# A change to a kernel

A Trainium2 kernel in raw Bass. Each change is traced through the code before it is run; then its result is given, and at the end why.

## The inputs

From the reference program:

~~~python
kernel_name = 'mk_early_fusion_embed_d1_tok_img256_r4_3d9cda'
~~~

The reference program's inputs, by name, type and shape:

~~~text
x: float32 [8, 3, 224, 224]
x_txt: int32 [8, 77]
L0_tok_ln1_g: float32 [192]
L0_tok_ln1_b: float32 [192]
L0_tok_W1: float32 [192, 64]
L0_tok_b1: float32 [64]
L0_tok_ln2_g: float32 [64]
L0_tok_ln2_b: float32 [64]
L0_tok_Wp1: float32 [64, 64]
L0_tok_bp1: float32 [64]
L0_tok_lnp_g: float32 [64]
L0_tok_lnp_b: float32 [64]
L0_tok_Wp2: float32 [64, 64]
L0_tok_bp2: float32 [64]
L0_txt_tables: float32 [18, 1025, 64]
L0_attn_ln_gamma: float32 [64]
L0_attn_ln_beta: float32 [64]
L0_attn_W_qkv: float32 [768, 64]
L0_attn_W_gate: float32 [256, 64]
L0_attn_b_gate: float32 [256]
L0_attn_W_final: float32 [64, 256]
L0_attn_b_final: float32 [64]
L0_ffn_attention_mask: float32 [8, 1, 1, 1024]
L0_ffn_wr: float32 [64, 1]
L0_ffn_br: float32 [1]
L0_ffn_w1: float32 [64, 256]
L0_ffn_b1: float32 [256]
L0_ffn_w2: float32 [256, 64]
L0_ffn_b2: float32 [64]
~~~

## The kernel

This version passes the check below. Parts that the changes do not touch are left out, as marked.

~~~python
from contextlib import ExitStack
import numpy as np
import concourse.bass as bass
from concourse import mybir
from concourse.alu_op_type import AluOpType as ALU
F32 = mybir.dt.float32
BF16 = mybir.dt.bfloat16
I32 = mybir.dt.int32
ACT = mybir.ActivationFunctionType
AX = mybir.AxisListType
RMAX = bass.bass_isa.ReduceOp.max
B = 8
C, HW, PS = 3, 224, 8
GR = HW // PS
NI = GR * GR
L = 77
NU = NI + L
SEQ = 3 * NI + L
T = 7
PI, PT = NI // T, L // T
P = PI + PT
QW = GR // T
D = 64
FD = C * PS * PS
FC = FD // 2
H, DH = 8, 32
HQ = 4
INNER = H * DH
HID = 4 * D
EPS = 1e-5
SIZES = range(3, 21)
NS = len(SIZES)
TBL = 1024
PRIME = 31
SEL = int(0.5 * SEQ) - 1
KP = 96
BANK = 512
W4 = 4 * P
SLOTS = 3
# ... lines 40 to 49 stand in the diff
        for h in range(HQ):
            at = (s, h)
            names += [f"s{s}.{h}"]
            names += (FFN_JOBS.get(at, []) if prev else []) + OWN_JOBS.get(at, []) + (NEXT_JOBS.get(at, []) if nxt else [])
    return names
BODIES = {
    "prologue": ["W5", "W6", "P1", "P2", "W7", "P3", "A4", "W1", "W2", "A5", "W3", "W4", "A6", "A7",
                 "A1", "A2", "A8", "A9", "q0", "k0", "v0", "A3"],
    "first": body_jobs(True, False),
    "steady": body_jobs(True, True),
    "last": body_jobs(False, True),
    "epilogue": [j for s in sorted(FFN_JOBS) for j in FFN_JOBS[s]],
}
def slots_of(body):
    at = [(n - len(BODIES[body])) % SLOTS for n in range(len(BODIES[body]))]
    return {name: (at[n], at[:n].count(at[n])) for n, name in enumerate(BODIES[body])}
def in_slot(body, slot):
    return sum(k == slot for k, _ in slots_of(body).values())
def uses_before(body, slot, b):
    n = 0
    if body == "prologue":
        return n
    n += in_slot("prologue", slot)
    if body == "first":
        return n
    n += in_slot("first", slot)
    if body == "steady":
        return (b - 1) * in_slot("steady", slot) + n
    n += (B - 2) * in_slot("steady", slot)
    if body == "last":
        return n
    return n + in_slot("last", slot)
def build(nc, x, x_txt, p, out):
    ctx = ExitStack()
    with ctx:
# ... lines 85 to 92 left out
        before = sb("before", [128, P])
# ... lines 94 to 125 left out
        patches = sb("patches", [PI, C, PS, T * PS])
        pn_flat = sb("pn_flat", [128, T * FD])
        pn = pn_flat[0:PI, :].rearrange("p (t f) -> p t f", t=T)
# ... lines 129 to 146 left out
        qs = [sb(f"qs{g}", [128, HQ, 2, NU], BF16) for g in range(2)]
        ks = [sb(f"ks{g}", [128, HQ, 2, NU], BF16) for g in range(2)]
        v = [sb(f"v{g}", [P, T, HQ * DH]) for g in range(2)]
        gate = [sb(f"gate{g}", [128, NU]) for g in range(2)]
        e_flat = sb("e_flat", [128, 2 * HQ * NU])
        e = e_flat[0:P, :].rearrange("p (r h t q) -> p r h t q", r=2, h=HQ, t=T)
# ... lines 153 to 159 left out
        negmax = sb("negmax", [P, 2, HQ])
        s_all = sb("s_all", [P, 2, HQ])
        s_txt = sb("s_txt", [P, 2, HQ])
        den = sb("den", [P, 2, HQ])
        rden = sb("rden", [P, 2, HQ])
        vs = sb("vs", [P, 2, HQ, DH])
# ... lines 166 to 221 left out
        placed = [sem(f"head{h}_placed") for h in range(HQ)]
# ... lines 223 to 243 left out
        def wait_placed(eng, quads):
            for h in range(HQ):
# ... lines 246 to 248 left out
        class Job:
            def __init__(self, body, name, b):
                self.k, turn = slots_of(body)[name]
                self.n = uses_before(body, self.k, b) + turn
                self.tile = slot[self.k]
            def wait_free(self, pe):
                wait(pe, drained[self.k], self.n)
            def wait_filled(self, eng):
                eng.wait_ge(filled[self.k], self.n + 1)
            def wait_drained(self, eng):
                eng.wait_ge(drained[self.k], self.n + 1)
            def fill(self, ins):
                ins.then_inc(filled[self.k], 1)
            def drain(self, ins):
                ins.then_inc(drained[self.k], 1)
# ... lines 264 to 277 left out
        def run(eng, iteration, prologue, epilogue):
# ... lines 279 to 282 left out
            iteration("last", B - 1, False, True)
# ... lines 284 to 294 left out
        def _(sp):
            def load(dst, src, s, elements=False):
                sp.dma_start(dst, src, allow_slow_non_contiguous=elements).then_inc(s, 16)
            def load_patches(b):
                for q in range(QW):
                    for c in range(C):
                        load(patches[q:PI:QW, c, :, :],
# ... lines 302 to 348 left out
            def place_quad(g, turn):
                for ready, side, r in ((q_top_ready, 0, 0), (k_top_ready, 1, 2), (q_mid_ready, 0, 1), (k_mid_ready, 1, 3)):
                    sp.wait_ge(ready, turn + 1)
                    for h in range(HQ):
# ... lines 353 to 355 left out
                for h in range(HQ):
                    for side, r in ((0, 2), (0, 3), (1, 0), (1, 1)):
                        place(g, side, h, r)
            def place_text(b):
                sp.wait_ge(text_ready, b + 1)
                for t in range(T):
                    load(h_all[PI:P, b, t, :], text[t:L:T, :], text_placed)
            def store(b):
                for c in range(3):
                    sp.wait_ge(out_ready, 3 * b + c + 1)
                    n = P if c == 2 else PI
# ... lines 367 to 389 left out
        def _(pool):
# ... lines 391 to 407 left out
            step(pool.affine_select(out=images[:, :], in_=images[:, :], compare_op=ALU.is_gt, fill=0.0,
                                     base=PI, pattern=[[0, P]], channel_multiplier=-1))
            step(pool.affine_select(out=v_weight[:, :], in_=v_weight[:, :], compare_op=ALU.is_gt, fill=0.5,
                                     base=PI, pattern=[[0, 1]], channel_multiplier=-1))
            step(pool.affine_select(out=copies[:, :], in_=copies[:, :], compare_op=ALU.is_gt, fill=1.0,
                                     base=PI, pattern=[[0, 1]], channel_multiplier=-1))
# ... lines 414 to 418 left out
            def gather(b, sizes):
                pool.wait_ge(ids_now_ready, b + 1)
                settle(pool)
                for n in sizes:
                    pool.indirect_dma_start(
                        out=rows[:, n, :], out_offset=None,
                        in_=p["L0_txt_tables"].rearrange("n r d -> (n r) d"),
                        in_offset=bass.IndirectOffsetOnAxis(ap=ids_now[:, n:n + 1], axis=0)).then_inc(rows_in, 16)
            def find_rstd(k, b, parts):
                pool.wait_ge(var_ready[k], b + 1)
                settle(pool)
                chain(pool.tensor_scalar(ve[k][0:parts, :], mv[k][0:parts, :, 1], EPS, None, ALU.add))
# ... lines 431 to 439 left out
            def make_hub(b):
                pool.wait_ge(u_ready, b + 1)
                chain(pool.tensor_tensor(h_all[:, b, :, :], h_all[:, b, :, :], u[:, :, :], ALU.add))
                chain.sync()
                pool.tensor_tensor(h_all[:, b, :, :], h_all[:, b, :, :],
                                   bf_rep[0:P, :].unsqueeze(1).to_broadcast([P, T, D]), ALU.add).then_inc(hub_ready, 1)
# ... lines 446 to 451 left out
            def make_base(b):
                pool.wait_ge(w_ready, b + 1)
                wait(pool, out_ready, 3 * b)
                pool.tensor_tensor(base[:, :, :], h2[:, :, :], w[:, :, :], ALU.add).then_inc(base_ready, 1)
            def gelu_arg(body, c, g):
# ... lines 457 to 459 left out
                chain(pool.tensor_scalar(hT[g][:, :], hT[g][:, :], 0.044715, 1.0, ALU.mult, ALU.add))
# ... lines 461 to 466 left out
            def finish(body, c, b):
                pool.wait_ge(take_ready, b + 1)
                Job(body, "C5", c).wait_drained(pool)
                wait(pool, stored, 48 * b)
                for k in range(3):
# ... lines 472 to 478 left out
                    pool.tensor_tensor(o_c[k][:, :, :], o_c[k][:, :, :], base[:, :, :], ALU.add).then_inc(out_ready, 1)
            def prologue():
                find_rstd("p", 0, PI).then_inc(rstd_ready, 1)
                gather(0, range(0, 8))
                finish_norm("x", 0, x2, PI, x_normed)
                gather(0, range(8, NS))
                finish_norm("y", 0, y2, PI, y_normed)
                find_rstd("p", 1, PI).then_inc(rstd_ready, 1)
# ... lines 487 to 491 left out
            def iteration(body, b, nxt, prev):
                chain.restart()
                if nxt:
                    finish_norm("x", b + 1, x2, PI, x_normed)
# ... lines 496 to 501 left out
                if nxt:
                    finish_norm("y", b + 1, y2, PI, y_normed)
                if prev:
                    make_base(b - 1)
                if nxt:
                    find_rstd("p", b + 2, PI).then_inc(rstd_ready, 1)
# ... lines 508 to 531 left out
        def _(act):
# ... lines 533 to 581 left out
            def evict_patches(body, name, b, k):
                evict(body, name, b, pnT[0:FC, k, :], FC, PI)
            def silu_in(body, b):
                j = Job(body, "A6", b)
                j.wait_filled(act)
                j.drain(fold(lambda o, i: act.activation(o, i, ACT.Identity, scale=col[0:D, 2:3], bias=col[0:D, 3:4]),
                             zT[:, :], j.tile, D, PI))
# ... lines 589 to 591 left out
            def evict_tokens(body, b, dst_b):
                j = Job(body, "A7", b)
                j.wait_filled(act)
                j.drain(copy(h_all[0:PI, dst_b, :, :], j.tile[0:PI, 0:T * D].rearrange("p (t d) -> p t d", t=T)))
            def evict_embedded(body, name, c):
                j = Job(body, name, c)
                j.wait_filled(act)
                j.drain(copy(x2[0:PI, :, :], j.tile[0:PI, 0:T * D].rearrange("p (t d) -> p t d", t=T)))
# ... lines 600 to 617 left out
            def evict_values(body, b, g):
                j = Job(body, f"v{g}", b)
                j.wait_filled(act)
                j.drain(act.activation(v[g][:, :, :], j.tile[0:P, 0:T * HQ * DH].rearrange("p (t n) -> p t n", t=T),
                                       ACT.Copy, scale=v_weight[0:P, :]))
            def gates(body, b, g):
                j = Job(body, f"g{g}", b)
                j.wait_filled(act)
                j.drain(act.activation(gate[g][:, :], j.tile[:, 0:NU], ACT.Tanh, scale=0.5))
            def exp_scores(body, b, s, h):
                j = Job(body, f"s{s}.{h}", b)
                act.wait_ge(negmax_ready, (b * STEPS + s) * HQ + h + 1)
# ... lines 630 to 639 left out
            def evict_route(body, c, b):
                j = Job(body, "C2", c)
                j.wait_filled(act)
                wait(act, cand_ready, b)
                j.drain(copy(route[:, :], j.tile[0:P, 0:NU]))
            def evict_counts(body, c):
                j = Job(body, "C7", c)
                j.wait_filled(act)
                j.drain(copy(route[0:1, :], j.tile[0:1, 0:NU]))
            def prologue():
                fill_rows()
                token_weights()
                evict_patches("prologue", "P1", 0, 0)
                evict_patches("prologue", "P2", 0, 1)
                evict_embedded("prologue", "P3", 0)
                evict("prologue", "A4", 0, x2T[0:D, :], D, PI)
# ... lines 656 to 660 left out
                evict_tokens("prologue", 0, 0)
                evict_patches("prologue", "A1", 0, 0)
                evict_patches("prologue", "A2", 0, 1)
                evict("prologue", "A8", 0, uT[0:D, :], D, P)
                evict("prologue", "A9", 0, nT[0:D, :], D, P)
                evict_query_key("prologue", 0, "q", 0, 0)
                top_part("prologue", 0, "q", 0)
                evict_query_key("prologue", 0, "k", 0, 0)
                mid_part("q", 0)
                top_part("prologue", 0, "k", 0)
                mid_part("k", 0)
                evict_values("prologue", 0, 0)
                evict_embedded("prologue", "A3", 0)
            def iteration(body, b, nxt, prev):
                chain.restart()
                for s in range(STEPS):
                    for h in range(HQ):
                        at = (s, h)
                        exp_scores(body, b, s, h)
                        if at == (0, 1):
                            evict_query_key(body, b, "q", 1, 2 * b + 1)
                        if at == (0, 3):
                            top_part(body, b, "q", 1)
                        if at == (1, 0):
                            evict_query_key(body, b, "k", 1, 2 * b + 1)
                        if at == (1, 1):
                            top_part(body, b, "k", 1)
                        if at == (2, 1):
# ... lines 689 to 706 stand in the diff
                            if at == (7, 1):
                                gelu_tanh(b - 1, 0)
                            if at == (8, 1):
                                gelu_tanh(b - 1, 1)
                            if at == (8, 3):
                                evict_counts(body, b)
                        if nxt:
                            if at == (2, 0):
                                evict(body, "A4", b, x2T[0:D, :], D, PI)
                            if at == (2, 3):
                                evict_embedded(body, "A5", b)
                            if at == (4, 3):
                                silu_in(body, b)
                            if at == (5, 0):
                                silu_tanh(body, b)
                            if at == (6, 0):
                                evict_tokens(body, b, b + 1)
                            if at == (8, 0):
                                evict(body, "A8", b, uT[0:D, :], D, P)
                            if at == (8, 2):
                                evict(body, "A9", b, nT[0:D, :], D, P)
                            if at == (9, 1):
                                evict_query_key(body, b, "q", 0, 2 * b + 2)
                            if at == (9, 2):
                                top_part(body, b, "q", 0)
                            if at == (9, 3):
                                evict_query_key(body, b, "k", 0, 2 * b + 2)
                            if at == (10, 0):
# ... lines 735 to 749 stand in the diff
                evict(body, "C1", b, wT[0:D, :], D, P)
                evict_route(body, b, b)
                gelu_z(body, b, 0, 2 * b + 2)
                gelu_z(body, b, 1, 2 * b + 2)
                gelu_tanh(b, 0)
                gelu_tanh(b, 1)
                evict_counts(body, b)
            run(act, iteration, prologue, epilogue)
        @block.vector
        def _(dve):
            chain = Chain(dve, "dve_chain")
            def stats(k, src, parts, tiles=range(T)):
                for t in tiles:
                    chain(dve.bn_stats(st[k][0:parts, t, :], src(t)))
            def moments(k, b, parts):
                chain.sync()
                for t in range(T):
                    ins = dve.bn_aggr(mv[k][0:parts, t, :], st[k][0:parts, t, :])
                    if t < T - 1:
                        chain(ins)
                ins.then_inc(var_ready[k], 1)
            def center(k, b, dst, src, parts):
                moments(k, b, parts)
                chain.sync()
                dve.wait_ge(var_ready[k], b + 1)
                dve.tensor_tensor(dst[0:parts, :, :], src, mv[k][0:parts, :, 0:1].to_broadcast([parts, T, D]),
                                  ALU.subtract).then_inc(centered[k], 1)
            patch_tile = lambda t: patches[:, :, :, PS * t:PS * t + PS].rearrange("p c y x -> p (c y) x")
            def patch_stats(b, tiles):
                dve.wait_ge(patches_in, 16 * QW * C * (b + 1))
                stats("p", patch_tile, PI, tiles)
            def patch_norm(b, tiles):
                dve.wait_ge(rstd_ready, b + 1)
                for t in tiles:
                    ins = dve.tensor_scalar(pn[:, t, :].rearrange("p (f x) -> p f x", x=PS), patch_tile(t),
                                            mv["p"][0:PI, t, 0:1], rstd["p"][0:PI, t:t + 1], ALU.subtract, ALU.mult)
                    if t < T - 1:
                        chain(ins)
                    else:
                        ins.then_inc(patches_normed, 1)
            def embedded_stats(k, name, b):
                dve.wait_ge(embedded[name[1]], b + 1)
                stats(k, lambda t: x2[0:PI, t, :], PI)
            def embedded_center(k, b):
                center(k, b, x2, x2[0:PI, :, :], PI)
            def silu_product(b):
                dve.wait_ge(silu_in_ready, b + 1)
                dve.scalar_tensor_tensor(out=x3T[0:D, :], in0=x3T[0:D, :], scalar=1.0, in1=zT[:, :],
                                         op0=ALU.add, op1=ALU.mult).then_inc(silu_ready, 1)
            def pick_ids(b):
                wait(dve, rows_in, 16 * NS * b)
                dve.tensor_copy(ids_now[:, :], ids[:, :, b]).then_inc(ids_now_ready, 1)
            def sum_text(b):
                dve.wait_ge(rows_in, 16 * NS * (b + 1))
                wait(dve, text_placed, 16 * T * b)
                chain(dve.tensor_reduce(out=text[:, :], in_=rows[:, :, :].rearrange("p n d -> p d n"), axis=AX.X, op=ALU.add))
                chain.sync()
                dve.tensor_scalar(text[:, :], text[:, :], 1.0 / (NS + 1), None, ALU.mult).then_inc(text_ready, 1)
            def u_stats(body, c, b):
                Job(body, "A7", c).wait_drained(dve)
                dve.wait_ge(text_placed, 16 * T * (b + 1))
                wait(dve, hub_ready, b)
                stats("u", lambda t: h_all[:, b, t, :], P)
            def u_center(b):
                center("u", b, u, h_all[:, b, :, :], P)
            def n_stats(b):
                dve.wait_ge(u_ready, b + 1)
                stats("n", lambda t: u[:, t, :], P)
            def n_center(b):
                center("n", b, n2, u[:, :, :], P)
            def rests(k, turn):
                parts, top_ready, rest_ready = {"q": (qparts, q_top_ready, q_rest_ready),
                                                "k": (kparts, k_top_ready, k_rest_ready)}[k]
                dve.wait_ge(top_ready, turn + 1)
                dve.tensor_tensor(rest[k][:, :], rest[k][:, :], parts[:, 0, :], ALU.subtract).then_inc(rest_ready, 1)
            def maximum(body, b, s, h):
                j = Job(body, f"s{s}.{h}", b)
# ... lines 827 to 838 stand in the diff
                chain(dve.scalar_tensor_tensor(out=den[:, r, :], in0=s_all[:, r, :], scalar=1.5, in1=s_txt[:, r, :],
                                               op0=ALU.mult, op1=ALU.subtract))
            def reciprocals(s):
                chain.sync()
                chain(dve.reciprocal(rden[:, s % 2, :], den[:, s % 2, :]))
            def scale_values(s):
                g, t, r = s // T, s % T, s % 2
                chain.sync()
                dve.tensor_tensor(vs[:, r, :, :], v[g][:, t, :].rearrange("p (h d) -> p h d", h=HQ),
                                  rden[:, r, :].unsqueeze(2).to_broadcast([P, HQ, DH]), ALU.mult).then_inc(vs_ready, 1)
            def gate_output(b, g):
                dve.wait_ge(av_done, b * STEPS + T * (g + 1))
                dve.scalar_tensor_tensor(out=og[g][:, :], in0=gate[g][:, :], scalar=1.0, in1=o_acc[:, 0:NU],
                                         op0=ALU.add, op1=ALU.mult).then_inc(o_drained, 1)
            def add_residual(body, c, b):
                j = Job(body, "F", c)
                j.wait_filled(dve)
                dve.wait_ge(hub_ready, b + 1)
                wait(dve, base_ready, b)
                j.drain(dve.tensor_tensor(h2[:, :, :], j.tile[0:P, 0:T * D].rearrange("p (t d) -> p t d", t=T),
                                          h_all[:, b, :, :], ALU.add))
            def w_stats(body, c):
                Job(body, "F", c).wait_drained(dve)
                stats("w", lambda t: h2[:, t, :], P)
            def w_center(b):
                center("w", b, w, h2[:, :, :], P)
            def own_route(body, c, b):
                j = Job(body, "C2b", c)
                j.wait_filled(dve)
                wait(dve, take_ready, b)
                j.drain(dve.tensor_copy(w_tok[:, :], j.tile[0:P, 0:T]))
                j.wait_drained(dve)
                dve.sem_inc(own_route_ready)
            def compare(b, tiles, quads):
                dve.wait_ge(own_route_ready, b + 1)
                wait_placed(dve, quads)
                for t in tiles:
                    dve.tensor_scalar(less[t], route[:, :], w_tok[:, t:t + 1], None, ALU.is_lt).then_inc(less_ready, 1)
            def candidates(body, c, b):
                j = Job(body, "C8", c)
                j.wait_filled(dve)
                j.drain(dve.tensor_scalar(above_cnt[:, :], j.tile[0:P, 0:T], 1.0, None, ALU.add))
# ... lines 881 to 884 left out
                dve.tensor_reduce(out=edge[:, 0:1], in_=cand[:, :], axis=AX.X, op=ALU.max).then_inc(cand_ready, 1)
            def tied_tokens(b):
# ... lines 887 to 890 left out
                dve.tensor_reduce(out=tied_sum[:, :], in_=tied[:, :], axis=AX.X, op=ALU.add).then_inc(tied_ready, 1)
            def selection(body, c, b):
                j = Job(body, "C6", c)
# ... lines 894 to 896 left out
                chain(dve.tensor_tensor_scan(out=tie_no[:, :], data0=tied[:, :], data1=zeros7[0:P, :],
                                             initial=ties[:, 0:1], op0=ALU.add, op1=ALU.add))
                chain(dve.tensor_scalar(limit[:, 0:1], edge[:, 1:2], -1.0, float(SEL + 1), ALU.mult, ALU.add))
# ... lines 900 to 909 left out
                chain(dve.tensor_tensor(take[:, :, :], take[:, :, :], above[:, :].unsqueeze(1).to_broadcast([P, 3, T]), ALU.add))
# ... lines 911 to 913 left out
            def gelu_product(b, g):
                dve.wait_ge(gelu_tanh_ready, 2 * b + g + 1)
                dve.scalar_tensor_tensor(out=hT[g][:, :], in0=hT[g][:, :], scalar=1.0, in1=hz[g][:, :],
                                         op0=ALU.add, op1=ALU.mult).then_inc(gelu_ready, 1)
            def ffn_output(body, c, b):
                j = Job(body, "C5", c)
                j.wait_filled(dve)
                wait(dve, out_ready, 3 * b)
                j.drain(dve.tensor_tensor(ys[:, :, :], j.tile[0:P, 0:T * D].rearrange("p (t d) -> p t d", t=T),
                                          b2_rep[0:P, :].unsqueeze(1).to_broadcast([P, T, D]), ALU.add))
            def hash_text():
# ... lines 925 to 933 left out
                chain(dve.scalar_tensor_tensor(out=safe[:, :], in0=tokf[:, :], scalar=-1.0, in1=ok[:, :],
                                               op0=ALU.add, op1=ALU.mult))
                chain(dve.tensor_tensor_scan(out=good_run[:, :], data0=ok[:, :], data1=ok[:, :], initial=0.0,
                                             op0=ALU.mult, op1=ALU.add))
                chain.sync()
                chain(dve.tensor_copy(hashes[:, 0, 1:LC], safe[:, :]))
                for n in range(1, NG):
                    chain.sync()
                    chain(dve.scalar_tensor_tensor(out=hashes[:, n, 1:LC], in0=hashes[:, n - 1, 0:L],
                                                   scalar=float(PRIME), in1=safe[:, :], op0=ALU.mult, op1=ALU.add))
# ... lines 944 to 954 left out
            def text_ids():
# ... lines 956 to 958 left out
                chain(dve.tensor_tensor(ids[:, :, B:B + 1], found[:, :, 0:1], table_start[:, :, 0:1], ALU.add))
                chain.sync()
                j.drain(dve.tensor_tensor(ids[:, :, 0:B], found, table_start[:, :, :], ALU.add))
            def bias_rows():
# ... lines 963 to 965 left out
                j.drain(dve.tensor_tensor(w1[FC:FC + 1, 1, :], j.tile[0:1, 0:D], row[0:1, 0:D], ALU.add))
                j = Job("prologue", "W6", 0)
                j.wait_filled(dve)
                j.drain(dve.tensor_tensor(wp1[D:D + 1, :], j.tile[0:1, 0:D], row[0:1, D:2 * D], ALU.add))
            def prologue():
                hash_text()
                patch_stats(0, range(T))
                moments("p", 0, PI)
                patch_norm(0, range(T))
                bias_rows()
                text_ids()
                Job("prologue", "W7", 0).wait_drained(dve)
                pick_ids(0)
                embedded_stats("x", "P3", 0)
                embedded_center("x", 0)
                embedded_stats("y", "A5", 0)
                embedded_center("y", 0)
                patch_stats(1, range(T))
                moments("p", 1, PI)
                silu_product(0)
                sum_text(0)
                patch_norm(1, range(T))
                u_stats("prologue", 0, 0)
                u_center(0)
                n_stats(0)
                n_center(0)
                rests("q", 0)
                rests("k", 0)
                pick_ids(1)
            def iteration(body, b, nxt, prev):
                chain.restart()
                for s in range(STEPS):
                    last = s - 1 if s else STEPS - 1 if prev else None
# ... lines 999 to 1007 stand in the diff
                                scale_values(last)
                        if nxt:
                            if at == (0, 2):
                                embedded_stats("x", "A3", b + 1)
                            if at == (0, 3):
                                embedded_center("x", b + 1)
                            if at == (3, 2):
# ... lines 1015 to 1021 stand in the diff
                            if at == (4, 3):
                                patch_stats(b + 2, range(T // 2, T))
                            if at == (5, 0):
                                moments("p", b + 2, PI)
                            if at == (5, 2):
                                silu_product(b + 1)
                            if at == (6, 2):
                                u_stats(body, b, b + 1)
                            if at == (6, 3):
                                u_center(b + 1)
                            if at == (7, 2):
                                n_stats(b + 1)
                            if at == (7, 3):
# ... lines 1035 to 1043 stand in the diff
                            if at == (11, 2):
                                patch_norm(b + 2, range(T // 2, T))
                        if at == (1, 2):
                            rests("q", 2 * b + 1)
                        if at == (2, 1):
                            rests("k", 2 * b + 1)
                        if at == (8, 0):
                            gate_output(b, 0)
                        if prev:
                            if at == (1, 0):
                                gate_output(b - 1, 1)
                            if at == (1, 3):
                                add_residual(body, b, b - 1)
                            if at == (2, 2):
# ... lines 1058 to 1090 stand in the diff
                gate_output(b, 1)
                add_residual(body, b, b)
                w_stats(body, b)
                w_center(b)
                own_route(body, b, b)
                compare(b, range(T), 2 * b + 2)
                gelu_product(b, 0)
                gelu_product(b, 1)
                ffn_output(body, b, b)
                candidates(body, b, b)
                tied_tokens(b)
                selection(body, b, b)
            run(dve, iteration, prologue, epilogue)
        @block.tensor
        def _(pe):
            def job(body, name, c):
                j = Job(body, name, c)
                j.wait_free(pe)
                return j
            def transposes(j, src, parts, cols):
                settle(pe)
                for t in range(T):
                    a = tile_col(t, parts)
                    ins = pe.transpose(j.tile[0:cols, a:a + parts], src(t), ident[0:parts, 0:parts])
                j.fill(ins)
            def project(j, rows_, weights, xT):
                for a, z in pieces(NU):
                    ins = pe.matmul(j.tile[0:rows_, a:z], weights, xT[:, a:z], start=True, stop=True)
# ... lines 1119 to 1159 left out
            def patch_transposes(body, names, c, b):
                pe.wait_ge(patches_normed, b + 1)
                for name in names:
                    k = int(name[1]) - 1
                    transposes(job(body, name, c), lambda t: pn[:, t, k * FC:(k + 1) * FC], PI, FC)
            def embed(body, names, c):
                Job(body, names[0], c).wait_drained(pe)
                token_major(job(body, names[1], c), PI, [(pnT[0:FC, 0, :], w1[0:FC, 0, :]), (pnT[:, 1, :], w1[:, 1, :])])
            def x2_transposes(body, c, b):
                pe.wait_ge(x_normed, b + 1)
                transposes(job(body, "A4", c), lambda t: x2[0:PI, t, :], PI, D)
            def pool_in(body, c):
                Job(body, "A4", c).wait_drained(pe)
                token_major(job(body, "A5", c), PI, [(x2T[:, :], wp1[:, :])])
            def y2_transposes(body, c, b):
                pe.wait_ge(y_normed, b + 1)
                transposes(job(body, "A6", c), lambda t: y2[0:PI, t, :], PI, D)
            def pool_out(body, c, b):
                pe.wait_ge(silu_ready, b + 1)
                token_major(job(body, "A7", c), PI, [(x3T[:, :], wp2[:, :])])
# ... lines 1180 to 1190 left out
            def values(body, c, g):
                j = job(body, f"v{g}", c)
                a = 2 * INNER + g * 128
                for t in range(T):
                    ins = pe.matmul(j.tile[0:P, t * 128:(t + 1) * 128], nT[:, t * P:(t + 1) * P], wqkv[:, a:a + 128],
                                    start=True, stop=True)
                j.fill(ins)
            def gates(body, c, g):
                project(job(body, f"g{g}", c), 128, wgate[:, g * 128:(g + 1) * 128], uT)
# ... lines 1200 to 1209 left out
            def attend(b, s):
                t, r = s % T, s % 2
                pe.wait_ge(vs_ready, b * STEPS + s + 1)
                if t == 0:
                    wait(pe, o_drained, 2 * b + s // T)
                for a, z in pieces(NU):
                    for h in range(HQ):
# ... lines 1217 to 1220 left out
            def output_projection(body, c, b):
                pe.wait_ge(o_drained, 2 * (b + 1))
                token_major(job(body, "F", c), P, [(og[g][:, :], wfinal[:, g, :]) for g in range(2)])
            def w_transposes(body, c, b):
                pe.wait_ge(w_ready, b + 1)
                transposes(job(body, "C1", c), lambda t: w[:, t, :], P, D)
            def routing(body, c):
                Job(body, "C1", c).wait_drained(pe)
                project(job(body, "C2", c), P, wroute[:, :], wT)
            def hidden(body, c, g):
                project(job(body, f"C{3 + g}", c), 128, wh[:, g * 128:(g + 1) * 128], wT)
            def route_transposes(body, c):
                Job(body, "C2", c).wait_drained(pe)
                j = job(body, "C2b", c)
# ... lines 1235 to 1238 left out
            def count_heavier(body, c, b):
                pe.wait_ge(less_ready, T * (b + 1))
                j = job(body, "C7", c)
# ... lines 1242 to 1245 left out
            def count_transposes(body, c):
                Job(body, "C7", c).wait_drained(pe)
                j = job(body, "C8", c)
# ... lines 1249 to 1252 left out
            def ffn_out(body, c, b):
                pe.wait_ge(gelu_ready, 2 * (b + 1))
                token_major(job(body, "C5", c), P, [(hT[g][:, :], wy[:, g, :]) for g in range(2)])
            def count_ties(body, c, b):
                pe.wait_ge(tied_ready, b + 1)
                j = job(body, "C6", c)
                pe.matmul(j.tile[0:P, 0:1], before[0:P, :], tied_sum[:, :], start=True, stop=True)
                j.fill(pe.matmul(j.tile[0:P, 1:2], images[0:P, :], tied_sum[:, :], start=True, stop=True))
            def prologue():
                pe.wait_ge(consts_ready, 1)
                pe.wait_ge(rows_ready, 1)
                beta_products()
                patch_transposes("prologue", ("P1", "P2"), 0, 0)
                id_transposes()
                for name in ("W5", "W6"):
                    Job("prologue", name, 0).wait_drained(pe)
                embed("prologue", ("P2", "P3"), 0)
                x2_transposes("prologue", 0, 0)
                qkv_gate_transposes()
                pool_in("prologue", 0)
                final_transposes_and_betas()
                y2_transposes("prologue", 0, 0)
                pool_out("prologue", 0, 0)
                patch_transposes("prologue", ("A1", "A2"), 0, 1)
                u_transposes("prologue", 0, 0)
                n_transposes("prologue", 0, 0)
                Job("prologue", "W4", 0).wait_drained(pe)
                query_key("prologue", 0, "q", 0)
                query_key("prologue", 0, "k", 0)
                values("prologue", 0, 0)
                embed("prologue", ("A2", "A3"), 0)
            def iteration(body, b, nxt, prev):
                for s in range(STEPS):
                    for h in range(HQ):
                        at = (s, h)
                        scores(body, b, s, h)
# ... lines 1289 to 1301 stand in the diff
                            if at == (8, 3):
                                count_heavier(body, b, b - 1)
                            if at == (9, 2):
# ... lines 1305 to 1322 stand in the diff
                            if at == (2, 3):
                                pool_in(body, b)
                            if at == (4, 3):
                                y2_transposes(body, b, b + 1)
                            if at == (6, 0):
                                pool_out(body, b, b + 1)
                            if at == (8, 0):
                                u_transposes(body, b, b + 1)
                            if at == (8, 2):
                                n_transposes(body, b, b + 1)
                            if at == (9, 1):
# ... lines 1334 to 1346 stand in the diff
                    elif prev:
                        attend(b - 1, STEPS - 1)
            def epilogue(body, b):
                attend(b, STEPS - 1)
                output_projection(body, b, b)
                w_transposes(body, b, b)
                routing(body, b)
                hidden(body, b, 0)
                route_transposes(body, b)
                hidden(body, b, 1)
                count_heavier(body, b, b)
                ffn_out(body, b, b)
                count_transposes(body, b)
                count_ties(body, b, b)
            run(pe, iteration, prologue, epilogue)
PARAMETERS = [
    "L0_tok_ln1_g", "L0_tok_ln1_b", "L0_tok_W1", "L0_tok_b1", "L0_tok_ln2_g", "L0_tok_ln2_b", "L0_tok_Wp1",
    "L0_tok_bp1", "L0_tok_lnp_g", "L0_tok_lnp_b", "L0_tok_Wp2", "L0_tok_bp2", "L0_txt_tables", "L0_attn_ln_gamma",
    "L0_attn_ln_beta", "L0_attn_W_qkv", "L0_attn_W_gate", "L0_attn_b_gate", "L0_attn_W_final", "L0_attn_b_final",
    "L0_ffn_wr", "L0_ffn_br", "L0_ffn_w1", "L0_ffn_b1", "L0_ffn_w2", "L0_ffn_b2",
]
def kernel(**inputs):
    import concourse.bacc as bacc
    from concourse.bass_utils import run_bass_kernel_spmd
    nc = bacc.Bacc("TRN2", target_bir_lowering=False, num_devices=1)
    arrays, args = {}, {}
    for name in ["x", "x_txt", *PARAMETERS]:
        a = np.ascontiguousarray(inputs[name])
# ... lines 1375 to 1380 left out
~~~

## The check

Each version is built for the chip and then run in the instruction-level simulator with its race detector on. The run must end, and the outputs must be finite and agree with the reference within bounds. A version can fail by a data race, a semaphore race, a deadlock, NaN or inf, wrong values, a read of memory that it has not written, or a refusal by the build. The simulator fills memory that was never written with NaN and refuses most reads of bytes that still belong to an earlier tile.

## Change 1, to the kernel above

~~~diff
--- before.py
+++ after.py
@@ -40,10 +40,10 @@
 STEPS = 2 * T
 PARTS = [((0, 0), (0, 2)), ((0, 1), (1, 2)), ((1, 0), (2, 0)), ((1, 1), (2, 1))]
 NEXT_JOBS = {(2, 0): ["A4"], (2, 3): ["A5"], (4, 3): ["A6"], (6, 0): ["A7"], (8, 0): ["A8"], (8, 2): ["A9"],
-             (9, 1): ["q0"], (9, 3): ["k0"], (10, 2): ["v0"], (12, 0): ["A1"], (12, 1): ["A2"], (13, 0): ["A3"]}
-OWN_JOBS = {(0, 1): ["q1"], (1, 0): ["k1"], (3, 1): ["v1"], (5, 1): ["g1"], (6, 2): ["g0"]}
-FFN_JOBS = {(1, 2): ["F"], (3, 3): ["C1"], (4, 1): ["C2"], (4, 2): ["C3"], (5, 0): ["C2b"], (5, 2): ["C4"],
-            (8, 3): ["C7"], (9, 2): ["C5"], (10, 0): ["C8"], (11, 2): ["C6"]}
+             (9, 1): ["q0"], (9, 3): ["k0"], (11, 0): ["v0"], (11, 3): ["A1"], (12, 0): ["A2"], (12, 3): ["A3"]}
+OWN_JOBS = {(0, 1): ["q1"], (1, 0): ["k1"], (6, 2): ["g0"], (7, 0): ["g1"], (7, 2): ["v1"]}
+FFN_JOBS = {(1, 2): ["F"], (3, 2): ["C1"], (4, 0): ["C2"], (4, 1): ["C3"], (4, 2): ["C2b"], (5, 2): ["C4"],
+            (8, 3): ["C7"], (9, 2): ["C5"], (10, 0): ["C8"], (12, 2): ["C6"]}
 def body_jobs(nxt, prev):
     names = []
     for s in range(STEPS):
@@ -689,18 +689,18 @@
                             mid_part("q", 2 * b + 1)
                         if at == (2, 2):
                             mid_part("k", 2 * b + 1)
-                        if at == (3, 1):
-                            evict_values(body, b, 1)
-                        if at == (5, 1):
-                            gates(body, b, 1)
                         if at == (6, 2):
                             gates(body, b, 0)
+                        if at == (7, 0):
+                            gates(body, b, 1)
+                        if at == (7, 2):
+                            evict_values(body, b, 1)
                         if prev:
-                            if at == (3, 3):
+                            if at == (3, 2):
                                 evict(body, "C1", b, wT[0:D, :], D, P)
+                            if at == (4, 0):
+                                evict_route(body, b, b - 1)
                             if at == (4, 1):
-                                evict_route(body, b, b - 1)
-                            if at == (4, 2):
                                 gelu_z(body, b, 0, 2 * b + 2)
                             if at == (5, 2):
                                 gelu_z(body, b, 1, 2 * b + 2)
@@ -735,15 +735,15 @@
                                 top_part(body, b, "k", 0)
                             if at == (10, 1):
                                 mid_part("q", 2 * b + 2)
-                            if at == (10, 2):
+                            if at == (11, 0):
                                 evict_values(body, b, 0)
-                            if at == (10, 3):
+                            if at == (11, 1):
                                 mid_part("k", 2 * b + 2)
+                            if at == (11, 3):
+                                evict_patches(body, "A1", b, 0)
                             if at == (12, 0):
-                                evict_patches(body, "A1", b, 0)
-                            if at == (12, 1):
                                 evict_patches(body, "A2", b, 1)
-                            if at == (13, 0):
+                            if at == (12, 3):
                                 evict_embedded(body, "A3", b)
                 chain.restart()
             def epilogue(body, b):
@@ -827,12 +827,13 @@
                 j.wait_filled(dve)
                 dve.tensor_reduce(out=negmax[:, s % 2, h:h + 1], in_=j.tile[0:P, 0:NU], axis=AX.X, op=ALU.max,
                                   negate=True).then_inc(negmax_ready, 1)
-            def text_sums(body, b, s):
-                if s == STEPS - 1:
+            def text_sums(body, b, s, heads):
+                if s == STEPS - 1 and heads.stop == HQ:
                     dve.wait_ge(drained[SLOTS - 1], uses_before(body, SLOTS - 1, b))
                 else:
-                    Job(body, f"s{s}.{HQ - 1}", b).wait_drained(dve)
-                chain(dve.tensor_reduce(out=s_txt[:, s % 2, :], in_=e[:, s % 2, :, :, PI:P], axis=AX.XY, op=ALU.add))
+                    Job(body, f"s{s}.{heads.stop - 1}", b).wait_drained(dve)
+                a, z = heads.start, heads.stop
+                chain(dve.tensor_reduce(out=s_txt[:, s % 2, a:z], in_=e[:, s % 2, a:z, :, PI:P], axis=AX.XY, op=ALU.add))
             def denominators(s):
                 r = s % 2
                 chain.sync()
@@ -999,9 +1000,11 @@
                     for h in range(HQ):
                         at = (s, h)
                         maximum(body, b, s, h)
+                        if h == HQ - 1:
+                            text_sums(body, b, s, range(0, 2))
                         if last is not None:
                             if h == 0:
-                                text_sums(body, b, last)
+                                text_sums(body, b, last, range(2, HQ))
                                 denominators(last)
                             if h == 1:
                                 reciprocals(last)
@@ -1015,7 +1018,7 @@
                                 embedded_stats("y", "A5", b + 1)
                             if at == (3, 3):
                                 embedded_center("y", b + 1)
-                            if at == (4, 0):
+                            if at == (4, 1):
                                 sum_text(b + 1)
                             if at == (4, 2):
                                 patch_stats(b + 2, range(0, T // 2))
@@ -1035,9 +1038,8 @@
                                 n_center(b + 1)
                             if at == (9, 3):
                                 rests("q", 2 * b + 2)
-                            if at == (10, 2):
+                            if at == (10, 3):
                                 rests("k", 2 * b + 2)
-                            if at == (10, 3):
                                 pick_ids(b + 2)
                             if at == (11, 1):
                                 patch_norm(b + 2, range(0, T // 2))
@@ -1058,33 +1060,37 @@
                                 w_stats(body, b)
                             if at == (2, 3):
                                 w_center(b - 1)
+                            if at == (4, 3):
+                                own_route(body, b, b - 1)
                             if at == (5, 1):
-                                own_route(body, b, b - 1)
+                                compare(b - 1, range(0, 1), 2 * b + 2)
                             if at == (5, 3):
-                                compare(b - 1, range(0, 1), 2 * b + 2)
+                                compare(b - 1, range(1, 2), 2 * b + 2)
+                            if at == (6, 0):
+                                compare(b - 1, range(2, 3), 2 * b + 2)
                             if at == (6, 1):
-                                compare(b - 1, range(1, 3), 2 * b + 2)
+                                compare(b - 1, range(3, 4), 2 * b + 2)
                             if at == (7, 0):
-                                compare(b - 1, range(3, 4), 2 * b + 2)
+                                compare(b - 1, range(4, 5), 2 * b + 2)
                             if at == (7, 1):
-                                compare(b - 1, range(4, 6), 2 * b + 2)
+                                compare(b - 1, range(5, 6), 2 * b + 2)
                             if at == (8, 1):
                                 compare(b - 1, range(6, 7), 2 * b + 2)
                             if at == (8, 2):
                                 gelu_product(b - 1, 0)
                             if at == (8, 3):
                                 gelu_product(b - 1, 1)
-                            if at == (9, 2):
+                            if at == (10, 0):
                                 ffn_output(body, b, b - 1)
-                            if at == (10, 0):
+                            if at == (10, 1):
                                 candidates(body, b, b - 1)
-                            if at == (11, 0):
+                            if at == (11, 3):
                                 tied_tokens(b - 1)
-                            if at == (11, 3):
+                            if at == (13, 0):
                                 selection(body, b, b - 1)
                 chain.restart()
             def epilogue(body, b):
-                text_sums(body, b, STEPS - 1)
+                text_sums(body, b, STEPS - 1, range(2, HQ))
                 denominators(STEPS - 1)
                 reciprocals(STEPS - 1)
                 scale_values(STEPS - 1)
@@ -1289,13 +1295,13 @@
                         if prev:
                             if at == (1, 2):
                                 output_projection(body, b, b - 1)
-                            if at == (3, 3):
+                            if at == (3, 2):
                                 w_transposes(body, b, b - 1)
+                            if at == (4, 0):
+                                routing(body, b)
                             if at == (4, 1):
-                                routing(body, b)
+                                hidden(body, b, 0)
                             if at == (4, 2):
-                                hidden(body, b, 0)
-                            if at == (5, 0):
                                 route_transposes(body, b)
                             if at == (5, 2):
                                 hidden(body, b, 1)
@@ -1305,18 +1311,18 @@
                                 ffn_out(body, b, b - 1)
                             if at == (10, 0):
                                 count_transposes(body, b)
-                            if at == (11, 2):
+                            if at == (12, 2):
                                 count_ties(body, b, b - 1)
                         if at == (0, 1):
                             query_key(body, b, "q", 1)
                         if at == (1, 0):
                             query_key(body, b, "k", 1)
-                        if at == (3, 1):
-                            values(body, b, 1)
-                        if at == (5, 1):
-                            gates(body, b, 1)
                         if at == (6, 2):
                             gates(body, b, 0)
+                        if at == (7, 0):
+                            gates(body, b, 1)
+                        if at == (7, 2):
+                            values(body, b, 1)
                         if nxt:
                             if at == (2, 0):
                                 x2_transposes(body, b, b + 1)
@@ -1334,13 +1340,13 @@
                                 query_key(body, b, "q", 0)
                             if at == (9, 3):
                                 query_key(body, b, "k", 0)
-                            if at == (10, 2):
+                            if at == (11, 0):
                                 values(body, b, 0)
+                            if at == (11, 3):
+                                patch_transposes(body, ("A1",), b, b + 2)
                             if at == (12, 0):
-                                patch_transposes(body, ("A1",), b, b + 2)
-                            if at == (12, 1):
                                 patch_transposes(body, ("A2",), b, b + 2)
-                            if at == (13, 0):
+                            if at == (12, 3):
                                 embed(body, ("A2", "A3"), b)
                     if s:
                         attend(b, s - 1)
~~~

### Trace

1. Hunks in the diff's order.
   - Job tables: v0 to (11,0), A1 to (11,3), A2 to (12,0), A3 to (12,3). g1 goes to (7,0) and v1 to (7,2). C1 goes to (3,2), C2 to (4,0), C3 to (4,1), C2b to (4,2), C6 to (12,2). These decide the PSUM slot and the `filled`/`drained` counts of every job.
   - ACT: evictions of those jobs and `mid_part("k")` move alike. Buffers include `v`, `gate`, `wT`, `route`, `pnT`, `x2`.
   - DVE: `text_sums` is split into heads 0:2 at (s,3) and 2:4 one step later. Buffers are `e`, `s_txt`.
   - DVE schedule: `sum_text` (4,1), `rests("k")` (10,3), `own_route` (4,3), `compare` spread out, `ffn_output` (9,2) to (10,0), `candidates` (10,1), `tied_tokens` (11,3), `selection` (13,0).
   - PE: calls move to match the tables.

2. PE call order against the table. `body_jobs` appends the score, then FFN, OWN and NEXT jobs. The PE iteration calls `scores`, the `prev` block, the own block, then `nxt`. At (4,0)/(4,1)/(4,2) PE calls `routing`, `hidden(…,0)`, `route_transposes`; the table has C2, C3, C2b. At (7,0) g1, (7,2) v1, (11,3) A1, (12,0) A2, (12,3) A3 and (12,2) C6 also agree. The turns are consistent.

3. Text sums. Step s writes `s_txt[:, s%2, 0:2]` at (s,3), and that half was last read by `denominators(s-2)` at (s-1,0). `reciprocals` runs `chain.sync()` at (s-1,1), between the two. For s=0 of a steady body the reader is step 12 at (13,0), again with a sync at (13,1). The read of `e` waits on `Job(s{s}.1).wait_drained`, and heads 2:4 wait on s.3. At step 13 the upper half waits for all uses of slot 2: the last job in each iteration body is still s13.3, and (len-1-len)%3 = 2. Closed.

4. Does v1 at (7,2) arrive before `scale_values(7)` at (8,1)? In the steady order v1 is job n, s7.3 n+1, s8.0 n+2, A8 n+3, s8.1 n+4. A8 reuses v1's slot, so PE has waited for v1's drain before s8.1 is filled, and DVE waits for s8.1 in `maximum` at (8,1). In "last" s8.1 itself is n+3. Overwriting `v[1]` comes long after `scale_values(13)` at (0,1). `nT` is rewritten only by A9's eviction at (8,2), whose filling transposes stand behind `values` on PE. The Trainium skill's TensorE page says matmuls complete in program order. Closed.

5. g1 reads `uT` at (7,0), before A8 at (8,0). `gate[1]` was read by `gate_output(b-1, 1)` at (1,0) and, as `og[1]`, last by `output_projection` at (1,2). Both orders hold.

6. A1 at (11,3) waits for `patches_normed`, raised at t=6 in `patch_norm` at (11,2). DVE reaches that after `maximum(11,2)`, whose score PE issued before A1. No cycle here. `embed` waits for A2's drain at (12,0).

7. The slot pool on the FFN jobs that DVE drains. `slots_of` gives jobs slots round robin over three, and `job()` does `wait(pe, drained[self.k], self.n)`. So job n+3 cannot be filled until job n is drained. DVE begins every (s,h) with `maximum`, which does `j.wait_filled(dve)` on that score. A job drained in DVE's block at (s,h) must therefore not be job n of a score n+3 at or before (s,h).
   - F: (1,2), drained at (1,3). Score s1.3 is n+1. Fine.
   - C2b: (4,2), drained at (4,3). Order C2b n, s4.3 n+1, A6 n+2, s5.0 n+3; the drain at (4,3) is earlier. Fine.

8. C5: filled at (9,2), drained by `ffn_output`, now at (10,0). The steady list from there is s9.2, C5, s9.3, k0, s10.0, C8, since (9,2) has FFN `["C5"]` and (9,3) has NEXT `["k0"]`. With C5 = n: s9.3 = n+1, k0 = n+2, s10.0 = n+3. Is s10.0 in the slot of C5? Yes, at any offset modulo 3. Call that slot k and its count before C5 N. C5 has turn count N, s10.0 has N+1. PE must see `drained[k] >= N+1` before filling s10.0.

9. Who can raise it to N+1? Only C5's drain: `j.drain(dve.tensor_tensor(ys…))` in `ffn_output`. DVE at (10,0) first runs `maximum(body, b, 10, 0)`, waiting for `filled[k] >= N+2`, which only the s10.0 fill gives. ACT's exp of s10.0 needs `negmax_ready` from that same `maximum`. PE waits on DVE and DVE waits on PE. Earlier the call stood at (9,2), after `maximum(9,2)`, a score before C5, so C5 was drained before s10.0 was needed.

10. Could the hidden middle of `scores` avoid the wait? Filling an undrained slot would destroy C5, and the other producers all obtain their tile through `job(body, …)`. `Job.wait_free` exists for exactly that use. The printed structure leaves the cycle standing.

11. C6, likewise: filled at (12,2), drained by `selection`, now at (13,0). The steady list is s12.2, C6, s12.3, A3, s13.0. Here s13.0 is n+3, and `maximum(13,0)` precedes `selection`. The drain lines in `selection` are left out, but its `Job(body, "C6", c)` is the only consumer of that job. A second cycle of the same form, reached later.

12. C8: (10,0), drained at (10,1). Then s10.1 n+1, s10.2 n+2, s10.3 n+3. Fine. In "first" no FFN job exists, and in "last" k0 and A3 are absent, so s10.0 and s13.0 are only n+2. The fault belongs to the steady body, met first at b=1.

13. `route` still waits for `cand_ready` before being overwritten. The aliases, if any, of `less[t]` are left out, so moving its writes earlier cannot be judged further.

14. Weighing: the cycle at C5 and s10.0 in the first steady iteration is independent of timing and comes ahead of the C6 cycle. No earlier fault was found in the printed lines. The forecast is that PE stops before s10.0 while DVE waits for its maximum, and the run never ends.

Verdict before the run: it deadlocks (chance of passing: 4 in 100).

### Result

The version deadlocked.

~~~text
DeadlockException: Deadlock detected!
simulate(): machine quiescent with 19 timeline(s) still parked — deadlock:
  core 0 I-1001: parked on SemWait { wait: SyncWait { sync_type: semaphore, id: 163, ant_name: Some("cand_ready"), wait_mode: sem_ge_reg, wait_value: None, wait_reg: Some("Pool_Pool_run_fori_872_i_snap_875") }, receive_overhead_ns: 8 }
  core 0 I-1795: parked on SemWait { wait: SyncWait { sync_type: semaphore, id: 152, ant_name: Some("negmax_ready"), wait_mode: sem_ge_reg, wait_value: None, wait_reg: Some("Activation_tmp_1792") }, receive_overhead_ns: 8 }
  core 0 I-3218: parked on SemWait { wait: SyncWait { sync_type: semaphore, id: 102, ant_name: Some("slot2_filled"), wait_mode: sem_ge_reg, wait_value: None, wait_reg: Some("DVE_tmp_3215") }, receive_overhead_ns: 7 }
  core 0 I-380: parked on SemWait { wait: SyncWait { sync_type: semaphore, id: 141, ant_name: Some("k_top_ready"), wait_mode: sem_ge_reg, wait_value: None, wait_reg: Some("SP_tmp_372") }, receive_overhead_ns: 0 }
[cut]
~~~

## Trying a fix

Steps 8 and 9 found this fault. C5 is steady job 58 and s10.0 job 61 of 83, both slot 2, which is DVE's `slot2_filled`; ACT's `negmax_ready` is the other end. Step 11's C6 needs the same cure: draining at the latest (s,h) before job n+3's maximum.

~~~diff
--- before.py
+++ after.py
@@ -1081,5 +1081,5 @@
                             if at == (8, 3):
                                 gelu_product(b - 1, 1)
-                            if at == (10, 0):
+                            if at == (9, 3):
                                 ffn_output(body, b, b - 1)
                             if at == (10, 1):
@@ -1087,5 +1087,5 @@
                             if at == (11, 3):
                                 tied_tokens(b - 1)
-                            if at == (13, 0):
+                            if at == (12, 3):
                                 selection(body, b, b - 1)
                 chain.restart()
~~~

At (9,3) and (12,3) DVE has passed only jobs n+1, so C5 and C6 drain before s10.0 and s13.0 are awaited. Both jobs are filled earlier on PE, and no job table or count changes. Every other job drained by DVE is released before its n+3 score. The remaining risk is what the first deadlock hid: left-out waits in `selection`, or a race on an alias of `less[t]`, whose writes now come earlier. Chance of passing: 85 in 100.

The patched version passed the check.

The pass confirms that draining C5 at (9,3) and C6 at (12,3) ends the deadlock; the C6 move was not tested alone, and nothing was run on a chip. The patch cures the fault and gives up one head of each delay. The cause's "ACT's `negmax_ready` is the other end" is false: the cycle joins DVE and PE, which waits for C5's drain, while ACT only waits behind it.

## Why change 1 failed

The deciding rule comes from the code: there are three slots, and `wait_free` does `wait(pe, drained[self.k], self.n)`, so job n+3 waits for the drain of job n. Before the change `ffn_output` ran at (9,2), ahead of DVE's wait for s10.0, which was job n+3. `selection` ran at (11,3) after C6 at (11,2); in the steady body job n+3 was then A1, which ACT drains, and the first score behind it was s12.1, so that drain also came in time.

A chip would hang too: these are ordinary semaphore waits that nothing can meet, which the Trainium skill's page on debugging hangs names as a usual cause.

The trace in hindsight. The forecast was right, and steps 8 and 9 decided it. Step 10 rests on the left-out body of `scores`, and step 11 on left-out lines of `selection`; the result supports the first of these.

Step 11's second cycle was never reached in a run, because the first stops the machine earlier, and the patched version removes both together. The patched version keeps the moves of steps 3 to 6, so its pass supports those steps. It also keeps the earlier writes of `less[t]`, which step 13 left open, and the check found no fault in them.

To carry over. When a consumer call or a job is moved in a round-robin slot schedule, list the jobs of each body variant and check that the drain of job n comes, on its engine, before any wait of that engine that needs the fill of job n + `SLOTS` or of a later job, whether directly or through another engine.
